# A change to a kernel

A Trainium2 kernel in Tile for eight cores. Each change is traced through the code before it is run; then its result is given, and at the end why.

## The inputs

From the reference program:

~~~python
kernel_name = 'mk_prb_d1_jaxref_r8_add70f'
~~~

The reference program's inputs, by name, type and shape, before any split over the cores:

~~~text
L0_attn_hidden_states: bfloat16 [4, 1024, 128]
L0_attn_W_q: bfloat16 [128, 128]
L0_attn_W_k: bfloat16 [128, 128]
L0_attn_W_v: bfloat16 [128, 128]
L0_attn_W_b: bfloat16 [128, 4]
L0_attn_conv_w_q: bfloat16 [128, 4]
L0_attn_conv_w_k: bfloat16 [128, 4]
L0_attn_conv_w_v: bfloat16 [128, 4]
L0_attn_fir_short_w: bfloat16 [4, 32, 3]
L0_attn_fir_long_w: bfloat16 [4, 32, 31]
L0_attn_W_fuse1: bfloat16 [512, 256]
L0_attn_b_fuse1: bfloat16 [256]
L0_attn_W_fuse2: bfloat16 [256, 16]
L0_attn_b_fuse2: bfloat16 [16]
L0_attn_others_log_tau: bfloat16 [4]
L0_attn_norm_w: bfloat16 [32]
L0_attn_W_o: bfloat16 [128, 128]
L0_ffn_Wgate: bfloat16 [128, 8]
L0_ffn_bgate: bfloat16 [8]
L0_ffn_W1: bfloat16 [8, 128, 256]
L0_ffn_b1: bfloat16 [8, 256]
L0_ffn_W2: bfloat16 [8, 128, 256]
L0_ffn_b2: bfloat16 [8, 256]
L0_ffn_Wg: bfloat16 [8, 256, 256]
L0_ffn_bg: bfloat16 [8, 256]
L0_ffn_Wl: bfloat16 [8, 256, 256]
L0_ffn_bl: bfloat16 [8, 256]
L0_ffn_W3: bfloat16 [8, 256, 128]
L0_ffn_b3: bfloat16 [8, 128]
~~~

## The kernel

This version passes the check below.

~~~python
import numpy as np
import ml_dtypes
import concourse.bass as bass
import concourse.tile as tile
from concourse import mybir
from concourse.libnrt import PhysicalAddress
from concourse.replica_groups import get_dma_mask_from_physical, logical_to_physical_core_id
BF = mybir.dt.bfloat16
F32 = mybir.dt.float32
ALU = mybir.AluOpType
AF = mybir.ActivationFunctionType
AX = mybir.AxisListType
POOL = mybir.EngineType.Pool
X = "L0_attn_hidden_states"
LEVELS = (2, 4, 8, 16, 32, 64)
HALO = 64
N = 512
def input_shard_spec():
    return {X: (("core_a", "core_b"), "hbm", None)}
def _consts():
    i = np.arange(128)
    r, c = i[:, None], i[None, :]
    blocks = {}
    blocks["ident"] = (r == c) * 1.0
    low = (r == c + 1) & (c % 2 == 0)
    blocks["m2l"] = low * 1.0
    blocks["m2u"] = low.T * 1.0
    for b in LEVELS:
        same = (r // (2 * b)) == (c // (2 * b))
        blocks["mu%d" % b] = (same & ((r // b) % 2 == 0) & ((c // b) % 2 == 1)) * 1.0
    blocks["mA"] = (c >= r) * 1.0
    hb = (r // 32) == (c // 32)
    blocks["bo"] = hb * 1.0
    blocks["bo2"] = hb * 2.0
    blocks["bo32"] = hb / 32.0
    blocks["ones"] = np.ones((128, 128))
    blocks["zero"] = np.zeros((128, 128))
    names = list(blocks)
    arr = np.concatenate([blocks[n] for n in names], axis=1).astype(ml_dtypes.bfloat16)
    return names, np.ascontiguousarray(arr)
def _route(arm, rank):
    me = int(arm) % 128
    base = arm.logical - arm.logical % 8
    phys = logical_to_physical_core_id(base + rank, arm.node_id_4)
    pa = PhysicalAddress.from_phys(phys, node_id=arm.node_id_4)
    return dict(pid=pa.pnc, routing_id=pa.rid, dma_engine_mask=get_dma_mask_from_physical(me, phys))
def kernel(tc, ins, outs):
    nc = tc.nc
    V, S, G, PE, SP = nc.vector, nc.scalar, nc.gpsimd, nc.tensor, nc.sync
    I = {k[3:]: v for k, v in ins.items()}
    x = ins[X]
    out = outs[0]
    names, arr = _consts()
    NCONST = arr.shape[1]
    cdram = nc.inline_tensor(arr, name="kconsts")
    from contextlib import ExitStack
    es = ExitStack()
    with es:
        cp = es.enter_context(tc.tile_pool(name="cp", bufs=1))
        wp = es.enter_context(tc.tile_pool(name="wp", bufs=2))
        psA = es.enter_context(tc.tile_pool(name="psA", bufs=4, space=bass.MemoryType.PSUM))
        psF = es.enter_context(tc.tile_pool(name="psF", bufs=3, space=bass.MemoryType.PSUM))
        psO = es.enter_context(tc.tile_pool(name="psO", bufs=1, space=bass.MemoryType.PSUM))
        dp = es.enter_context(tc.tile_pool(name="dp", bufs=1, space=bass.MemoryType.DRAM))
        def ct(name, shape, dt=BF):
            return cp.tile(shape, dt, name=name)
        def pa(dt=F32):
            return psA.tile([128, 512], dt, name="pa", tag="pa")
        def py_():
            return pa()[:, 0:256]
        def pf(dt=F32):
            return psF.tile([128, 512], dt, name="pf", tag="pf")
        x_h = ct("x_h", [HALO, 128])
        x_snd = ct("x_snd", [HALO, 128])
        recvS = ct("recvS", [128, 128])
        recv = ct("recv", [128, 8, 512])
        out_sb = ct("out_sb", [128, 4, 128])
        x_tm = ct("x_tm", [128, 4, 128])
        SP.dma_start(out=x_tm[:], in_=x[0].rearrange("(p t) d -> p t d", t=4))
        S.dma_start(out=x_snd[:], in_=x[0, 512 - HALO:512, :])
        G.memset(x_h[:].bitcast(F32), 0.0)
        G.memset(recvS[:].bitcast(F32), 0.0)
        G.memset(recv[:, 0:3].bitcast(F32), 0.0)
        V.memset(recv[:, 3:8].bitcast(F32), 0.0)
        ccm = es.enter_context(tc.collective(replica_groups=[list(range(8))], shared_outs=[x_h[:], recvS[:], recv[:]], sems=3))
        semH, semS, semO = ccm.sems
        epsb = ct("epsb", [128, 4], F32)
        for i, v in enumerate((1e-5, 2e-6, 1e-6, 0.0)):
            V.memset(epsb[:, i:i + 1], v)
        def rsqrt(dst, src, ei, tmp):
            n = src.shape[0]
            S.activation(tmp, src, AF.Ln, bias=epsb[0:n, ei:ei + 1])
            return S.activation(dst, tmp, AF.Exp, scale=-0.5)
        cb = ct("cb", [128, NCONST])
        idt = ct("idt", [128, 128])
        SP.dma_start(out=idt[:], in_=cdram[:, 0:128])
        C = {n: cb[:, i * 128:(i + 1) * 128] for i, n in enumerate(names)}
        ident = idt[:]
        C["ident"] = ident
        wqkv = ct("wqkv", [128, 3, 128])
        cw = ct("cw", [128, 3, 512])
        ld = ((0, "attn_W_q", "attn_conv_w_q"), (1, "attn_W_k", "attn_conv_w_k"), (2, "attn_W_v", "attn_conv_w_v"))
        for i, w, c in (ld[1], ld[0], ld[2]):
            SP.dma_start(out=wqkv[:, i, :], in_=I[w][:, :])
            S.dma_start(out=cw[:, i, :], in_=I[c][:, :].rearrange("c j -> (c j)").partition_broadcast(128))
            if i == 1:
                SP.dma_start(out=cb[:], in_=cdram[:, :])
        S.preload_act_table_set("natural_log_exp_and_others")
        wb = ct("wb", [128, 4])
        SP.dma_start(out=wb[:], in_=I["attn_W_b"][:, :])
        wgate = ct("wgate", [128, 8])
        SP.dma_start(out=wgate[:], in_=I["ffn_Wgate"][:, :])
        bgate = ct("bgate", [128, 8])
        SP.dma_start(out=bgate[:], in_=I["ffn_bgate"][:].partition_broadcast(128))
        fsw = ct("fsw", [128, 3])
        flw = ct("flw", [128, 31])
        SP.dma_start(out=fsw[:], in_=I["attn_fir_short_w"][:, :, :].rearrange("h c j -> (h c) j"))
        SP.dma_start(out=flw[:], in_=I["attn_fir_long_w"][:, :, :].rearrange("h c j -> (h c) j"))
        W1 = ct("W1", [128, 8, 256])
        W2 = ct("W2", [128, 8, 256])
        Wg = ct("Wg", [128, 8, 2, 256])
        Wl = ct("Wl", [128, 8, 2, 256])
        W3 = ct("W3", [128, 8, 2, 128])
        b3 = ct("b3", [8, 128])
        wf1 = ct("wf1", [128, 4, 256])
        wf2 = ct("wf2", [128, 2, 16])
        bf2 = ct("bf2", [128, 16])
        ltau = ct("ltau", [128, 4])
        nw = ct("nw", [128, 1])
        wo = ct("wo", [128, 128])
        brow = ct("brow", [66, 128])
        def load_ffn(lo, hi):
            SP.dma_start(out=W1[:, lo:hi], in_=I["ffn_W1"][lo:hi].rearrange("e h f -> h e f"))
            SP.dma_start(out=W2[:, lo:hi], in_=I["ffn_W2"][lo:hi].rearrange("e h f -> h e f"))
            for Wt, n in ((Wg, "Wg"), (Wl, "Wl"), (W3, "W3")):
                SP.dma_start(out=Wt[:, lo:hi].rearrange("h e k f -> h (e k) f"), in_=I["ffn_" + n][lo:hi].rearrange("e (k h) f -> h (e k) f", h=128))
        for i, n in enumerate(("b1", "b2", "bg", "bl")):
            SP.dma_start(out=brow[16 * i:16 * i + 16, :], in_=I["ffn_" + n][:, :].rearrange("e (k f) -> (e k) f", f=128))
        SP.dma_start(out=brow[64:66, :], in_=I["attn_b_fuse1"][:].rearrange("(k f) -> k f", f=128))
        SP.dma_start(out=ltau[:], in_=I["attn_others_log_tau"][:].partition_broadcast(128))
        load_ffn(0, 2)
        SP.dma_start(out=wf1[:], in_=I["attn_W_fuse1"][:, :].rearrange("(k p) f -> p k f", p=128))
        SP.dma_start(out=wf2[:], in_=I["attn_W_fuse2"][:, :].rearrange("(k p) f -> p k f", p=128))
        SP.dma_start(out=bf2[:], in_=I["attn_b_fuse2"][:].partition_broadcast(128))
        load_ffn(2, 5)
        for h in range(4):
            SP.dma_start(out=nw[32 * h:32 * h + 32, :], in_=I["attn_norm_w"][:].rearrange("(c o) -> c o", o=1))
        SP.dma_start(out=wo[:], in_=I["attn_W_o"][:, :])
        SP.dma_start(out=b3[:], in_=I["ffn_b3"][:, :])
        load_ffn(5, 8)
        for arm in tc.SwitchCoreId([POOL], n=128):
            rank = arm.logical % 8
            if rank % 2 == 0:
                ccm.remote_dma(x_h[:], x_snd[:], remote_sem=semH, **_route(arm, rank + 1))
            else:
                src = logical_to_physical_core_id(arm.logical - 1, arm.node_id_4)
                ne = bin(get_dma_mask_from_physical(src, int(arm) % 128)).count("1")
                ccm.wait_inc(semH, ne, acquire=[x_h[:]])
        st = ct("st", [128, 5, 6], F32)
        mv = ct("mv", [128, 5, 2], F32)
        rstd = ct("rstd", [128, 5], F32)
        for t in range(4):
            V.bn_stats(st[:, t], x_tm[:, t, :])
            V.bn_aggr(mv[:, t], st[:, t])
        lnv = ct("lnv", [128, 5], F32)
        rsqrt(rstd[:, 0:4], mv[:, 0:4, 1], 0, lnv[:, 0:4])
        xn = ct("xn", [128, 5, 128])
        for t in range(4):
            V.tensor_scalar(xn[:, t], x_tm[:, t, :], mv[:, t, 0:1], rstd[:, t:t + 1], ALU.subtract, ALU.mult)
        wf = ct("wf", [128, 3, 4, 128])
        for i in (1, 0, 2):
            V.tensor_mul(wf[:, i], wqkv[:, i, :].unsqueeze(1).to_broadcast([128, 4, 128]),
                         cw[:, i, :].rearrange("p (c j) -> p j c", j=4))
        hst = V.bn_stats(st[0:HALO, 4], x_h[:])
        V.bn_aggr(mv[0:HALO, 4], st[0:HALO, 4])
        hexp = rsqrt(rstd[0:HALO, 4:5], mv[0:HALO, 4:5, 1], 0, lnv[0:HALO, 4:5])
        with tc.issue_after(hexp.ins):
            spre = S.preload_act_table_set("silu_and_others")
        V.tensor_scalar(xn[0:HALO, 4], x_h[:], mv[0:HALO, 4, 0:1], rstd[0:HALO, 4:5], ALU.subtract, ALU.mult)
        xnT = ct("xnT", [128, HALO + N])
        xT = ct("xT", [128, N])
        px = pf(BF)
        for t in range(4):
            PE.transpose(px[:, t * 128:(t + 1) * 128], x_tm[:, t], ident)
        S.copy(xT[:].rearrange("d (p t) -> d t p", t=4), px[:].rearrange("d (t p) -> d t p", t=4))
        pn = pa(BF)
        for t in range(4):
            PE.transpose(pn[:, t * 128:(t + 1) * 128], xn[:, t], ident)
        V.tensor_copy(xnT[:, HALO:].rearrange("d (p t) -> d t p", t=4), pn[:].rearrange("d (t p) -> d t p", t=4))
        ph = pa(BF)
        PE.transpose(ph[:, 0:HALO], xn[0:HALO, 4], ident[0:HALO, 0:HALO])
        V.tensor_copy(xnT[:, 0:HALO], ph[:, 0:HALO])
        xo = xnT[:, HALO:]
        po = psO.tile([128, 512], F32, name="po", tag="po")
        PE.matmul(po[:], lhsT=C["zero"], rhs=xo, start=True, stop=False, skip_group_check=True)
        def tok(ap, t):
            return ap.rearrange("c (p t) -> c t p", t=4)[:, t, :]
        p = pf()
        for t in range(4):
            PE.matmul(p[:, t * 8:(t + 1) * 8], lhsT=tok(xT[:], t), rhs=wgate[:], start=True, stop=True)
        p2 = pf()
        PE.matmul(p2[:, 0:8], lhsT=C["ones"], rhs=wgate[:], start=True, stop=True)
        csg = ct("csg", [128, 8], F32)
        V.tensor_copy(csg[:], p2[:, 0:8])
        bgf = ct("bgf", [128, 8], F32)
        V.tensor_copy(bgf[:], bgate[:])
        gt = ct("gt", [128, 4, 8], F32)
        V.tensor_mul(gt[:], csg[:].unsqueeze(1).to_broadcast([128, 4, 8]), mv[:, 0:4, 0:1].to_broadcast([128, 4, 8]))
        V.tensor_tensor(gt[:], p[:, 0:32].rearrange("p (t e) -> p t e", t=4), gt[:], ALU.subtract)
        V.tensor_mul(gt[:], gt[:], rstd[:, 0:4].unsqueeze(2).to_broadcast([128, 4, 8]))
        V.tensor_add(gt[:], gt[:], bgf[:].unsqueeze(1).to_broadcast([128, 4, 8]))
        m8 = ct("m8", [128, 4, 8], F32)
        for t in range(4):
            V.max(m8[:, t], gt[:, t])
        dd = ct("dd", [128, 4], F32)
        V.tensor_tensor(dd[:], m8[:, :, 0], m8[:, :, 1], ALU.subtract)
        with tc.issue_after(spre.ins):
            S.activation(dd[:], dd[:], AF.Tanh, scale=0.5)
        w2 = ct("w2", [128, 4], F32)
        V.tensor_scalar(w2[:], dd[:], -0.5, 0.5, ALU.mult, ALU.add)
        g1 = ct("g1", [128, 4, 8], F32)
        g2 = ct("g2", [128, 4, 8], F32)
        V.tensor_tensor(g1[:], gt[:], m8[:, :, 0:1].to_broadcast([128, 4, 8]), ALU.is_ge)
        V.tensor_tensor(g2[:], gt[:], m8[:, :, 1:2].to_broadcast([128, 4, 8]), ALU.is_ge)
        V.tensor_mul(g1[:], g1[:], dd[:].unsqueeze(2).to_broadcast([128, 4, 8]))
        V.tensor_mul(g2[:], g2[:], w2[:].unsqueeze(2).to_broadcast([128, 4, 8]))
        comb = ct("comb", [128, 4, 8])
        V.tensor_add(comb[:], g1[:], g2[:])
        combT = ct("combT", [8, N])
        p = pf(BF)
        for t in range(4):
            PE.transpose(p[0:8, t * 128:(t + 1) * 128], comb[:, t], ident)
        V.tensor_copy(combT[:].rearrange("e (p t) -> e t p", t=4), p[0:8, :].rearrange("e (t p) -> e t p", t=4))
        cdr = dp.tile([8, N], BF, name="cdr")
        SP.dma_start(out=cdr[:, :], in_=combT[:])
        cbc = ct("cbc", [128, 8, N])
        SP.dma_start(out=cbc[:], in_=cdr[:, :].partition_broadcast(128))
        for t in range(4):
            PE.matmul(po[:, t * 128:(t + 1) * 128], lhsT=tok(combT[:], t), rhs=b3[:], start=False, stop=False, skip_group_check=True)
        bT = ct("bT", [128, 66], F32)
        p = pf(BF)
        PE.transpose(p[:, 0:66], brow[:], ident[0:66, 0:66])
        V.tensor_copy(bT[:], p[:, 0:66])
        Uo = ct("Uo", [128, 6, 4, 4, 128])
        zer = [G.memset(Uo[:, li].bitcast(F32), 0.0) for li in range(6)]
        Yb = ct("Yb", [128, 5, 4, 4, 128])
        zer += [G.memset(Yb[:, li].bitcast(F32), 0.0) for li in range(5)]
        for z in zer:
            tc.add_manual_dep(z.ins, hst.ins.name, mybir.DependencyInfo(mybir.DependencyClass.Sync, mybir.DependencyReason.DATA))
        kT = ct("kT", [128, N])
        qT = ct("qT", [128, N])
        vT = ct("vT", [128, 32 + N])
        for i, dst in ((1, kT[:]), (0, qT[:]), (2, vT[:, 32:])):
            p = pa()
            for j in (3, 2, 1, 0):
                PE.matmul(p[:, 3 - j:], lhsT=wf[:, i, j], rhs=xnT[:, HALO:HALO - 3 + j + N], start=(j == 3), stop=False, skip_group_check=True)
            for j in (2, 1, 0):
                PE.matmul(p[:, 0:3 - j], lhsT=wf[:, i, j], rhs=xnT[:, HALO - 3 + j:HALO], start=False, stop=(j == 0), skip_group_check=True)
            S.activation(dst, p[:], AF.Silu)
        p = pa()
        for j in range(4):
            PE.matmul(p[:, 0:32], lhsT=wf[:, 2, j], rhs=xnT[:, HALO - 35 + j:HALO - 3 + j], start=(j == 0), stop=(j == 3))
        vsilu = S.activation(vT[:, 0:32], p[:, 0:32], AF.Silu)
        wbr = ct("wbr", [128, 4, 32])
        V.tensor_copy(wbr[:], wb[:].unsqueeze(2).to_broadcast([128, 4, 32]))
        p = pa()
        PE.matmul(p[:], lhsT=wbr[:].rearrange("p h c -> p (h c)"), rhs=xo, start=True, stop=True)
        sb = ct("sb", [128, N])
        thb = ct("thb", [128, N], F32)
        with tc.issue_after(vsilu.ins):
            S.activation(thb[:], p[:], AF.Tanh, scale=0.5)
            pre = S.preload_act_table_set("natural_log_exp_and_others")
            tc.keep_in_program_order(pre)
        V.tensor_scalar(thb[:], thb[:], 1.0, 1e-18, ALU.add, ALU.max)
        sqk = ct("sqk", [128, N])
        sqq = ct("sqq", [128, N])
        V.tensor_mul(sqk[:], kT[:], kT[:])
        V.tensor_mul(sqq[:], qT[:], qT[:])
        kp = ct("kp", [128, N])
        qn = ct("qn", [128, N])
        vp = ct("vp", [128, N])
        rk = ct("rk", [128, N])
        rq = ct("rq", [128, N])
        tmp_rk = ct("tmp_rk", [128, N], F32)
        tmp_rq = ct("tmp_rq", [128, N], F32)
        itau = ct("itau", [128, 4], F32)
        with tc.issue_after(pre.ins):
            p = pa()
            PE.matmul(p[:], lhsT=C["bo2"], rhs=sqk[:], start=True, stop=True)
            rsqrt(rk[:], p[:], 1, tmp_rk[:])
            S.activation(thb[:], thb[:], AF.Ln)
            S.activation(sb[:], thb[:], AF.Exp, scale=0.5)
            p = pa()
            PE.matmul(p[:], lhsT=C["bo"], rhs=sqq[:], start=True, stop=True)
            rsqrt(rq[:], p[:], 2, tmp_rq[:])
            last_exp = S.activation(itau[:], ltau[:], AF.Exp, scale=-1.0)
        V.tensor_mul(rk[:], rk[:], sb[:])
        V.tensor_mul(kp[:], kT[:], rk[:])
        V.tensor_mul(vp[:], vT[:, 32:], sb[:])
        V.tensor_mul(qn[:], qT[:], rq[:])
        TTT = ct("TTT", [128, 4, 1152])
        def Tv(h, w):
            return TTT[:, h, 512 * w:512 * w + 512].rearrange("p (t j) -> p t j", t=4)
        def upd(h, b):
            q = 512 + b
            v = TTT[:, h, 0:2 * q].rearrange("p (w q) -> p w q", w=2)[:, :, 0:512]
            return v.rearrange("p w (n two b) -> p w n two b", two=2, b=b)[:, :, :, 0, :]
        nM = ct("nM", [128, 4, 4, 128])
        AT = ct("AT", [128, 4, 4, 128])
        def bct(ap):
            return ap.unsqueeze(1).to_broadcast([128, 4, ap.shape[-1]])
        def halves(ap, b, which):
            return ap.rearrange("p t (n two b) -> p t n two b", two=2, b=b)[:, :, :, which, :]
        def mask_half(ap, b, which):
            m = ap.rearrange("p (n two b) -> p n two b", two=2, b=b)[:, :, which, :]
            return m.unsqueeze(1).to_broadcast([128, 4, 128 // (2 * b), b])
        i2 = names.index("m2l")
        m2lu = cb[:, i2 * 128:(i2 + 2) * 128]
        for h in range(4):
            hs = slice(32 * h, 32 * h + 32)
            p = pa()
            for t in range(4):
                ts = slice(128 * t, 128 * t + 128)
                PE.matmul(p[:, ts], lhsT=kp[hs, ts], rhs=kp[hs, ts], start=True, stop=True)
            S.activation(nM[:, h].rearrange("p t j -> p (t j)"), p[:], AF.Copy, scale=-1.0)
            V.tensor_mul(TTT[:, h, 0:1024].rearrange("p (w t j) -> p w t j", w=2, t=4),
                         nM[:, h].unsqueeze(1).to_broadcast([128, 2, 4, 128]),
                         m2lu.rearrange("p (w j) -> p w j", w=2).unsqueeze(2).to_broadcast([128, 2, 4, 128]))
            V.tensor_add(TTT[:, h, 0:1024].rearrange("p (n j) -> p n j", n=8), TTT[:, h, 0:1024].rearrange("p (n j) -> p n j", n=8),
                         ident.unsqueeze(1).to_broadcast([128, 8, 128]))
            for li, b in enumerate(LEVELS[:2]):
                V.tensor_mul(halves(Uo[:, li, h], b, 1), halves(nM[:, h], b, 1), mask_half(C["mu%d" % b], b, 1))
        for li, b in enumerate(LEVELS):
            if li >= 2:
                for h in range(4):
                    G.tensor_mul(halves(Uo[:, li, h], b, 1), halves(nM[:, h], b, 1), mask_half(C["mu%d" % b], b, 1))
        B = ct("B", [128, 4, 4, 64])
        for src, o in ((kp, 32), (vp, 0)):
            p = pa(BF)
            for t in range(4):
                PE.transpose(p[:, t * 128:(t + 1) * 128], src[:, t * 128:(t + 1) * 128], ident)
            S.copy(B[:, :, :, o:o + 32], p[:].rearrange("p (t h d) -> p t h d", t=4, h=4))
        Kt = ct("Kt", [128, 4, 128])
        G.tensor_copy(Kt[:].rearrange("p t (h d) -> p t h d", h=4), B[:, :, :, 32:64])
        def two(ap, b, which):
            return ap.rearrange("p (n two b) -> p n two b", two=2, b=b)[:, :, which, :]
        def mg_y(li, h):
            b = LEVELS[li]
            py = py_()
            yv = py.rearrange("p (t n b) -> p t n b", t=4, b=b)
            for t in range(4):
                PE.matmul(yv[:, t], lhsT=Uo[:, li, h, t], rhs=two(Tv(h, 0)[:, t], b, 0), start=True, stop=True)
            S.copy(halves(Yb[:, li, h], b, 0), yv)
        def mg_z(li, h):
            b = LEVELS[li]
            last = b == 32
            Y = Yb[:, li, h]
            pz = pa()
            pv = pz[:].rearrange("p (w t n b) -> p w t n b", w=2, t=4, b=b)
            for t in range(4):
                if not last:
                    PE.matmul(pv[:, 0, t], lhsT=Tv(h, 1)[:, t], rhs=two(Y[:, t], b, 0), start=True, stop=True)
                PE.matmul(pv[:, 1, t], lhsT=Y[:, t], rhs=two(Tv(h, 1)[:, t], b, 1), start=True, stop=True)
            if last:
                V.tensor_add(halves(Tv(h, 1), b, 1), halves(Tv(h, 1), b, 1), pv[:, 1])
            else:
                u = upd(h, b)
                V.tensor_add(u, u, pz[:].rearrange("p (w n b) -> p w n b", w=2, b=b))
        units = [(li, h) for li in range(5) for h in range(4)]
        mg_y(*units[0])
        for i in range(len(units)):
            if i + 1 < len(units):
                mg_y(*units[i + 1])
            mg_z(*units[i])
        Ysb = ct("Ysb", [128, 4, 4, 64])
        R = ct("R", [128, 4, 4, 64])
        Ud = ct("Ud", [128, 4, 128])
        Wn = ct("Wn", [128, 4, 128])
        def uw_y(h):
            py = py_()
            pv = py.rearrange("p (t d) -> p t d", t=4)
            for t in range(4):
                PE.matmul(pv[:, t], lhsT=Tv(h, 1)[:, t], rhs=B[:, t, h], start=True, stop=True)
            S.copy(Ysb[:, h], pv)
        def uw_z(h):
            pz = pa()
            zv = pz[:, 0:256].rearrange("p (t d) -> p t d", t=4)
            for t in range(4):
                PE.matmul(zv[:, t], lhsT=Uo[:, 5, h, t], rhs=Ysb[:, h, t], start=True, stop=True)
            V.tensor_add(R[:, h], B[:, :, h], zv)
        def uw_u(h):
            hs = slice(32 * h, 32 * h + 32)
            pu = pa()
            uv = pu[:, 0:256].rearrange("p (t d) -> p t d", t=4)
            for t in range(4):
                PE.matmul(uv[:, t], lhsT=Tv(h, 1)[:, t], rhs=R[:, h, t], start=True, stop=True)
            V.tensor_copy(Ud[:, :, hs], uv[:, :, 0:32])
            S.activation(Wn[:, :, hs], uv[:, :, 32:64], AF.Copy, scale=-1.0)
        uw_y(0)
        for h in range(4):
            if h + 1 < 4:
                uw_y(h + 1)
            uw_z(h)
            if h:
                uw_u(h - 1)
        uw_u(3)
        for h in range(4):
            hs = slice(32 * h, 32 * h + 32)
            p = pa()
            for t in range(4):
                ts = slice(128 * t, 128 * t + 128)
                PE.matmul(p[:, ts], lhsT=kp[hs, ts], rhs=qn[hs, ts], start=True, stop=True)
            V.tensor_mul(AT[:, h], p[:].rearrange("p (t j) -> p t j", t=4), bct(C["mA"]))
        Gt = ct("Gt", [128, 4, 128])
        Nt = ct("Nt", [128, 4, 128])
        p = pa()
        for t in range(4):
            PE.matmul(p[:, t * 128:(t + 1) * 128], lhsT=Wn[:, t], rhs=Kt[:, t], start=True, stop=False)
            PE.matmul(p[:, t * 128:(t + 1) * 128], lhsT=ident, rhs=ident, start=False, stop=True)
        V.tensor_mul(Gt[:], p[:].rearrange("p (t j) -> p t j", t=4), bct(C["bo"]))
        p = pa()
        for t in range(4):
            PE.matmul(p[:, t * 128:(t + 1) * 128], lhsT=Kt[:, t], rhs=Ud[:, t], start=True, stop=True)
        V.tensor_mul(Nt[:], p[:].rearrange("p (t j) -> p t j", t=4), bct(C["bo"]))
        SPt = [None]
        xs = ct("SP1", [128, 256])
        p = pa()
        PE.matmul(p[:, 0:128], lhsT=Gt[:, 0], rhs=ident, start=True, stop=True)
        S.copy(xs[:, 128:256], p[:, 0:128])
        V.tensor_copy(xs[:, 0:128], Nt[:, 0])
        SPt.append(xs)
        for t in range(1, 4):
            w = 256 if t < 3 else 128
            xs2 = ct("SP%d" % (t + 1), [128, 256])
            p = pa()
            PE.matmul(p[:, 0:w], lhsT=Gt[:, t], rhs=SPt[t][:, 0:w], start=True, stop=True)
            V.tensor_add(xs2[:, 0:128], p[:, 0:128], Nt[:, t])
            if t < 3:
                S.copy(xs2[:, 128:256], p[:, 128:256])
            SPt.append(xs2)
        Send = SPt[4][:, 0:128]
        for arm in tc.SwitchCoreId([POOL], n=128):
            rank = arm.logical % 8
            if rank % 2 == 0:
                r = _route(arm, rank + 1)
                ccm.remote_dma(recvS[:], Send, remote_sem=semS, **r)
            else:
                src = logical_to_physical_core_id(arm.logical - 1, arm.node_id_4)
                ne = bin(get_dma_mask_from_physical(src, int(arm) % 128)).count("1")
                ccm.wait_inc(semS, ne, acquire=[recvS[:]])
        qt = ct("qt", [128, N])
        p = pa()
        for t in range(4):
            for h in range(4):
                PE.matmul(p[32 * h:32 * h + 32, t * 128:(t + 1) * 128], lhsT=Wn[:, t, 32 * h:32 * h + 32], rhs=AT[:, h, t], start=True, stop=True, tile_position=(0, 32 * h))
        V.tensor_add(qt[:], qn[:], p[:])
        qp = ct("qp", [128, N])
        V.tensor_copy(qp[:, 0:128], qt[:, 0:128])
        p = pa()
        for t in range(1, 4):
            PE.matmul(p[:, t * 128:(t + 1) * 128], lhsT=SPt[t][:, 128:256], rhs=qt[:, t * 128:(t + 1) * 128], start=True, stop=True)
        S.copy(qp[:, 128:512], p[:, 128:512])
        pd = pa()
        PE.matmul(pd[:], lhsT=C["zero"], rhs=qn[:], start=True, stop=False, skip_group_check=True)
        for t in range(4):
            ts = slice(128 * t, 128 * t + 128)
            for h in range(4):
                PE.matmul(pd[32 * h:32 * h + 32, ts], lhsT=Ud[:, t, 32 * h:32 * h + 32], rhs=AT[:, h, t], start=False, stop=False, tile_position=(0, 32 * h), skip_group_check=True)
            if t:
                PE.matmul(pd[:, ts], lhsT=SPt[t][:, 0:128], rhs=qt[:, ts], start=False, stop=False, skip_group_check=True)
        PE.matmul(pd[:], lhsT=recvS[:], rhs=qp[:], start=False, stop=True, skip_group_check=True)
        dT = ct("dT", [128, N])
        S.activation(dT[:], pd[:], AF.Copy, scale=float(2.0 ** -0.5))
        dg = ct("dg", [128, 34, 128])
        for lo, n, w in [(31, 3, fsw)] + [(j, min(4, 31 - j), flw[:, j:31]) for j in range(0, 31, 4)]:
            V.tensor_mul(dg[:, lo:lo + n], ident.unsqueeze(1).to_broadcast([128, n, 128]),
                         w[:, 0:n].unsqueeze(2).to_broadcast([128, n, 128]))
        fl = ct("fl", [128, N])
        fs = ct("fs", [128, N])
        p = pf()
        for j in range(3):
            PE.matmul(p[:], lhsT=dg[:, 31 + j], rhs=vT[:, 32 - 2 + j:32 - 2 + j + N], start=(j == 0), stop=(j == 2))
        S.copy(fs[:], p[:])
        p = pf()
        for j in range(31):
            PE.matmul(p[:], lhsT=dg[:, j], rhs=vT[:, 2 + j:2 + j + N], start=(j == 0), stop=(j == 30))
        S.copy(fl[:], p[:])
        def bias(i, e, f):
            c = 16 * i + 2 * e + f
            return bT[:, c:c + 1]
        zz = {}
        ss = {}
        def pick(late):
            return pa() if late else pf()
        def ffn_x(e, late=False):
            z = wp.tile([128, 2, N], BF, name="z")
            zz[e] = z
            for f in range(2):
                fsl = slice(f * 128, (f + 1) * 128)
                p1 = pick(late)
                PE.matmul(p1[:], lhsT=W1[:, e, fsl], rhs=xo, start=True, stop=True)
                x1 = wp.tile([128, N], BF, name="x1")
                S.activation(x1[:], p1[:], AF.Identity, bias=bias(0, e, f))
                p2 = pick(late)
                PE.matmul(p2[:], lhsT=W2[:, e, fsl], rhs=xo, start=True, stop=True)
                V.scalar_tensor_tensor(z[:, f], p2[:], bias(1, e, f), x1[:], ALU.add, ALU.mult)
        def ffn_g(e, after, late=False):
            z = zz[e]
            for f in range(2):
                fsl = slice(f * 128, (f + 1) * 128)
                p1 = pf()
                for k in range(2):
                    PE.matmul(p1[:], lhsT=Wg[:, e, k, fsl], rhs=z[:, k], start=(k == 0), stop=(k == 1))
                sg = wp.tile([128, N], BF, name="sg")
                with tc.issue_after(after.ins):
                    act = S.activation(sg[:], p1[:], AF.Silu, bias=bias(2, e, f))
                sc = wp.tile([128, N], BF, name="sc", bufs=4)
                G.tensor_mul(sc[:], sg[:], cbc[:, e])
                ss[e, f] = sc
            return act
        def ffn_l(e, late=False):
            z = zz[e]
            oo = wp.tile([128, 2, N], BF, name="oo")
            for f in range(2):
                fsl = slice(f * 128, (f + 1) * 128)
                p2 = pick(late)
                for k in range(2):
                    PE.matmul(p2[:], lhsT=Wl[:, e, k, fsl], rhs=z[:, k], start=(k == 0), stop=(k == 1))
                V.scalar_tensor_tensor(oo[:, f], p2[:], bias(3, e, f), ss[e, f][:], ALU.add, ALU.mult)
            for t in range(4):
                for f in range(2):
                    PE.matmul(po[:, t * 128:(t + 1) * 128], lhsT=tok(oo[:, f], t), rhs=W3[:, e, f], start=False, stop=False, skip_group_check=True)
        EA, EB = 3, 6
        ffn_x(0)
        for e in range(EA):
            last_silu = ffn_g(e, last_exp)
            if e + 1 < EA:
                ffn_x(e + 1)
            ffn_l(e)
        hid = ct("hid", [128, 2, N])
        for f in range(2):
            p = pa()
            for k, r in enumerate((xo, fs[:], fl[:], dT[:])):
                PE.matmul(p[:], lhsT=wf1[:, k, f * 128:(f + 1) * 128], rhs=r, start=(k == 0), stop=(k == 3))
            with tc.issue_after(last_silu.ins):
                gel = S.activation(hid[:, f], p[:], AF.Gelu, bias=bT[:, 64 + f:65 + f])
        p = pa()
        for t in range(4):
            for f in range(2):
                PE.matmul(p[:, t * 16:(t + 1) * 16], lhsT=hid[:, f, t * 128:(t + 1) * 128], rhs=wf2[:, f], start=(f == 0), stop=(f == 1))
        lg = ct("lg", [128, 4, 4, 4], F32)
        V.tensor_add(lg[:].rearrange("p t h j -> p t (h j)"), p[:, 0:64].rearrange("p (t c) -> p t c", t=4), bct(bf2[:]))
        zt = ct("zt", [128, 16, 4], F32)
        lgv = lg[:].rearrange("p t h j -> p (t h) j")
        V.tensor_mul(zt[:, :, 0:3].rearrange("p (t h) j -> p t h j", t=4), lg[:, :, :, 0:3],
                     itau[:].unsqueeze(1).unsqueeze(3).to_broadcast([128, 4, 4, 3]))
        mx = ct("mx", [128, 16], F32)
        V.tensor_reduce(mx[:], zt[:, :, 0:3], axis=AX.X, op=ALU.max)
        V.tensor_tensor(zt[:, :, 0:3], zt[:, :, 0:3], mx[:].unsqueeze(2).to_broadcast([128, 16, 3]), ALU.subtract)
        V.tensor_copy(zt[:, :, 3:4], lgv[:, :, 3:4])
        th = ct("th", [128, 16, 4], F32)
        S.activation(th[:], zt[:], AF.Tanh, scale=0.5)
        den = ct("den", [128, 16, 3], F32)
        ex = ct("ex", [128, 16, 3], F32)
        V.tensor_scalar(den[:], th[:, :, 0:3], -1.0, 1.0, ALU.mult, ALU.add)
        V.reciprocal(den[:], den[:])
        V.scalar_tensor_tensor(ex[:], th[:, :, 0:3], 1.0, den[:], ALU.add, ALU.mult)
        sm = ct("sm", [128, 16], F32)
        V.tensor_reduce(sm[:], ex[:], axis=AX.X, op=ALU.add)
        pr = ct("pr", [128, 16], F32)
        V.tensor_scalar(pr[:], th[:, :, 3], 0.5, 0.5, ALU.mult, ALU.add)
        pv_ = ct("pv_", [128, 16], F32)
        V.tensor_scalar(pv_[:], pr[:], 0.09, 0.9, ALU.mult, ALU.add)
        V.tensor_mul(pv_[:], pv_[:], pr[:])
        wgt = ct("wgt", [128, 16], F32)
        V.tensor_scalar(wgt[:], pv_[:], -1.0, 1.0, ALU.mult, ALU.add)
        V.reciprocal(sm[:], sm[:])
        V.tensor_mul(wgt[:], wgt[:], sm[:])
        pp = ct("pp", [128, 16, 4])
        V.tensor_mul(pp[:, :, 0:3], ex[:], wgt[:].unsqueeze(2).to_broadcast([128, 16, 3]))
        V.tensor_copy(pp[:, :, 3], pv_[:])
        ppr = ct("ppr", [128, 4, 4, 4, 32])
        for j in range(4):
            V.tensor_copy(ppr[:, j].rearrange("p t h c -> p (t h) c"), pp[:, :, j].unsqueeze(2).to_broadcast([128, 16, 32]))
        acc = ct("acc", [128, 4, N])
        for j, src in enumerate((fs[:], fl[:], dT[:], vT[:, 32:])):
            p = pa()
            for t in range(4):
                PE.matmul(p[:, t * 128:(t + 1) * 128], lhsT=ppr[:, j, t].rearrange("p h c -> p (h c)"), rhs=ident, start=True, stop=True)
            V.tensor_mul(acc[:, j], src, p[:])
        o = ct("o", [128, N])
        V.tensor_add(acc[:, 0], acc[:, 0], acc[:, 1])
        V.tensor_add(acc[:, 2], acc[:, 2], acc[:, 3])
        V.tensor_add(o[:], acc[:, 0], acc[:, 2])
        osq = ct("osq", [128, N])
        V.tensor_mul(osq[:], o[:], o[:])
        ffn_x(EA)
        for e in range(EA, EB):
            last_silu = ffn_g(e, gel)
            if e + 1 < EB:
                ffn_x(e + 1)
            ffn_l(e)
        p = pa()
        PE.matmul(p[:], lhsT=C["bo32"], rhs=osq[:], start=True, stop=True)
        orn = ct("orn", [128, N])
        tmp_orn = ct("tmp_orn", [128, N], F32)
        with tc.issue_after(last_silu.ins):
            pre2 = S.preload_act_table_set("natural_log_exp_and_others")
        with tc.issue_after(pre2.ins):
            orn_exp = rsqrt(orn[:], p[:], 0, tmp_orn[:])
        on = ct("on", [128, N])
        V.tensor_mul(on[:], o[:], orn[:])
        nwf = ct("nwf", [128, 1], F32)
        V.tensor_copy(nwf[:], nw[:])
        won = ct("won", [128, 128])
        V.tensor_scalar(won[:], wo[:], nwf[:], None, ALU.mult)
        ffn_x(EB, True)
        for e in range(EB, 8):
            ffn_g(e, orn_exp, True)
            if e + 1 < 8:
                ffn_x(e + 1, True)
            ffn_l(e, True)
        for t in range(4):
            PE.matmul(po[:, t * 128:(t + 1) * 128], lhsT=tok(on[:], t), rhs=won[:], start=False, stop=(t == 3), skip_group_check=True)
        V.tensor_add(out_sb[:].rearrange("p t d -> p (t d)"), x_tm[:].rearrange("p t d -> p (t d)"), po[:])
        for arm in tc.SwitchCoreId([POOL], n=128):
            rank = arm.logical % 8
            if rank:
                ccm.remote_dma(recv[:, rank, :], out_sb[:].rearrange("p t d -> p (t d)"), remote_sem=semO, **_route(arm, 0))
            else:
                tot = 0
                for r in range(1, 8):
                    src = logical_to_physical_core_id(arm.logical + r, arm.node_id_4)
                    tot += bin(get_dma_mask_from_physical(src, int(arm) % 128)).count("1")
                ccm.wait_inc(semO, tot, acquire=[recv[:]])
        of = out[:, :, :].rearrange("b s d -> (b s) d").rearrange("(r p t) d -> p r (t d)", r=8, t=4)
        SP.dma_start(out=of[:, 0, :], in_=out_sb[:].rearrange("p t d -> p (t d)"))
        SP.dma_start(out=of[:, 1:8, :], in_=recv[:, 1:8, :])
~~~

## The check

Each version is built for the chip and then run in the instruction-level simulator with its race detector on. The run must end, and the outputs must be finite and agree with the reference within bounds. A version can fail by a data race, a semaphore race, a deadlock, NaN or inf, wrong values, a read of memory that it has not written, or a refusal by the build. The simulator fills memory that was never written with NaN and refuses most reads of bytes that still belong to an earlier tile. Tile gives a tile its slot at its first write; tiles of one tag take their slots in the order in which the code first writes them, while other ready work may be reordered; a deadlock over slots is found when the kernel is built.

## Change 1, to the kernel above

~~~diff
--- before.py
+++ after.py
@@ -78,12 +78,18 @@
         x_tm = ct("x_tm", [128, 4, 128])
         SP.dma_start(out=x_tm[:], in_=x[0].rearrange("(p t) d -> p t d", t=4))
         S.dma_start(out=x_snd[:], in_=x[0, 512 - HALO:512, :])
+        wz = ct("wz", [128, 512])
+        V.memset(wz[:].bitcast(F32), 0.0)
         G.memset(x_h[:].bitcast(F32), 0.0)
         G.memset(recvS[:].bitcast(F32), 0.0)
         G.memset(recv[:, 0:3].bitcast(F32), 0.0)
         V.memset(recv[:, 3:8].bitcast(F32), 0.0)
         ccm = es.enter_context(tc.collective(replica_groups=[list(range(8))], shared_outs=[x_h[:], recvS[:], recv[:]], sems=3))
         semH, semS, semO = ccm.sems
+        S.preload_act_table_set("natural_log_exp_and_others")
+        po = psO.tile([128, 512], F32, name="po", tag="po")
+        for i in range(11):
+            PE.matmul(po[:], lhsT=wz[:, 0:128], rhs=wz[:], start=True, stop=True)
         epsb = ct("epsb", [128, 4], F32)
         for i, v in enumerate((1e-5, 2e-6, 1e-6, 0.0)):
             V.memset(epsb[:, i:i + 1], v)
@@ -102,10 +108,9 @@
         ld = ((0, "attn_W_q", "attn_conv_w_q"), (1, "attn_W_k", "attn_conv_w_k"), (2, "attn_W_v", "attn_conv_w_v"))
         for i, w, c in (ld[1], ld[0], ld[2]):
             SP.dma_start(out=wqkv[:, i, :], in_=I[w][:, :])
-            S.dma_start(out=cw[:, i, :], in_=I[c][:, :].rearrange("c j -> (c j)").partition_broadcast(128))
+            SP.dma_start(out=cw[:, i, :], in_=I[c][:, :].rearrange("c j -> (c j)").partition_broadcast(128))
             if i == 1:
                 SP.dma_start(out=cb[:], in_=cdram[:, :])
-        S.preload_act_table_set("natural_log_exp_and_others")
         wb = ct("wb", [128, 4])
         SP.dma_start(out=wb[:], in_=I["attn_W_b"][:, :])
         wgate = ct("wgate", [128, 8])
@@ -169,7 +174,7 @@
             V.tensor_scalar(xn[:, t], x_tm[:, t, :], mv[:, t, 0:1], rstd[:, t:t + 1], ALU.subtract, ALU.mult)
         wf = ct("wf", [128, 3, 4, 128])
         for i in (1, 0, 2):
-            V.tensor_mul(wf[:, i], wqkv[:, i, :].unsqueeze(1).to_broadcast([128, 4, 128]),
+            G.tensor_mul(wf[:, i], wqkv[:, i, :].unsqueeze(1).to_broadcast([128, 4, 128]),
                          cw[:, i, :].rearrange("p (c j) -> p j c", j=4))
         hst = V.bn_stats(st[0:HALO, 4], x_h[:])
         V.bn_aggr(mv[0:HALO, 4], st[0:HALO, 4])
@@ -186,12 +191,15 @@
         pn = pa(BF)
         for t in range(4):
             PE.transpose(pn[:, t * 128:(t + 1) * 128], xn[:, t], ident)
-        V.tensor_copy(xnT[:, HALO:].rearrange("d (p t) -> d t p", t=4), pn[:].rearrange("d (t p) -> d t p", t=4))
+        xd = xnT[:, HALO:].rearrange("d (p t) -> d t p", t=4)
+        V.tensor_copy(xd[:, 0:2], pn[:, 0:256].rearrange("d (t p) -> d t p", t=2))
+        S.copy(xd[:, 2:4], pn[:, 256:512].rearrange("d (t p) -> d t p", t=2))
+        for i in range(5):
+            PE.matmul(po[:], lhsT=xn[:, 3], rhs=wz[:], start=True, stop=True)
         ph = pa(BF)
         PE.transpose(ph[:, 0:HALO], xn[0:HALO, 4], ident[0:HALO, 0:HALO])
         V.tensor_copy(xnT[:, 0:HALO], ph[:, 0:HALO])
         xo = xnT[:, HALO:]
-        po = psO.tile([128, 512], F32, name="po", tag="po")
         PE.matmul(po[:], lhsT=C["zero"], rhs=xo, start=True, stop=False, skip_group_check=True)
         def tok(ap, t):
             return ap.rearrange("c (p t) -> c t p", t=4)[:, t, :]
@@ -250,40 +258,38 @@
         kT = ct("kT", [128, N])
         qT = ct("qT", [128, N])
         vT = ct("vT", [128, 32 + N])
-        for i, dst in ((1, kT[:]), (0, qT[:]), (2, vT[:, 32:])):
+        def proj(i, dst):
             p = pa()
             for j in (3, 2, 1, 0):
                 PE.matmul(p[:, 3 - j:], lhsT=wf[:, i, j], rhs=xnT[:, HALO:HALO - 3 + j + N], start=(j == 3), stop=False, skip_group_check=True)
             for j in (2, 1, 0):
                 PE.matmul(p[:, 0:3 - j], lhsT=wf[:, i, j], rhs=xnT[:, HALO - 3 + j:HALO], start=False, stop=(j == 0), skip_group_check=True)
-            S.activation(dst, p[:], AF.Silu)
-        p = pa()
-        for j in range(4):
-            PE.matmul(p[:, 0:32], lhsT=wf[:, 2, j], rhs=xnT[:, HALO - 35 + j:HALO - 3 + j], start=(j == 0), stop=(j == 3))
-        vsilu = S.activation(vT[:, 0:32], p[:, 0:32], AF.Silu)
-        wbr = ct("wbr", [128, 4, 32])
-        V.tensor_copy(wbr[:], wb[:].unsqueeze(2).to_broadcast([128, 4, 32]))
-        p = pa()
-        PE.matmul(p[:], lhsT=wbr[:].rearrange("p h c -> p (h c)"), rhs=xo, start=True, stop=True)
-        sb = ct("sb", [128, N])
-        thb = ct("thb", [128, N], F32)
-        with tc.issue_after(vsilu.ins):
-            S.activation(thb[:], p[:], AF.Tanh, scale=0.5)
-            pre = S.preload_act_table_set("natural_log_exp_and_others")
-            tc.keep_in_program_order(pre)
-        V.tensor_scalar(thb[:], thb[:], 1.0, 1e-18, ALU.add, ALU.max)
+            return S.activation(dst, p[:], AF.Silu)
         sqk = ct("sqk", [128, N])
         sqq = ct("sqq", [128, N])
-        V.tensor_mul(sqk[:], kT[:], kT[:])
-        V.tensor_mul(sqq[:], qT[:], qT[:])
         kp = ct("kp", [128, N])
         qn = ct("qn", [128, N])
         vp = ct("vp", [128, N])
         rk = ct("rk", [128, N])
         rq = ct("rq", [128, N])
+        sb = ct("sb", [128, N])
+        thb = ct("thb", [128, N], F32)
         tmp_rk = ct("tmp_rk", [128, N], F32)
         tmp_rq = ct("tmp_rq", [128, N], F32)
         itau = ct("itau", [128, 4], F32)
+        wbr = ct("wbr", [128, 4, 32])
+        V.tensor_copy(wbr[:], wb[:].unsqueeze(2).to_broadcast([128, 4, 32]))
+        proj(1, kT[:])
+        V.tensor_mul(sqk[:], kT[:], kT[:])
+        qsilu = proj(0, qT[:])
+        V.tensor_mul(sqq[:], qT[:], qT[:])
+        p = pa()
+        PE.matmul(p[:], lhsT=wbr[:].rearrange("p h c -> p (h c)"), rhs=xo, start=True, stop=True)
+        with tc.issue_after(qsilu.ins):
+            btanh = S.activation(thb[:], p[:], AF.Tanh, scale=0.5)
+        with tc.issue_after(btanh.ins):
+            pre = S.preload_act_table_set("natural_log_exp_and_others")
+        V.tensor_scalar(thb[:], thb[:], 1.0, 1e-18, ALU.add, ALU.max)
         with tc.issue_after(pre.ins):
             p = pa()
             PE.matmul(p[:], lhsT=C["bo2"], rhs=sqk[:], start=True, stop=True)
@@ -292,19 +298,14 @@
             S.activation(sb[:], thb[:], AF.Exp, scale=0.5)
             p = pa()
             PE.matmul(p[:], lhsT=C["bo"], rhs=sqq[:], start=True, stop=True)
-            rsqrt(rq[:], p[:], 2, tmp_rq[:])
-            last_exp = S.activation(itau[:], ltau[:], AF.Exp, scale=-1.0)
+            S.activation(itau[:], ltau[:], AF.Exp, scale=-1.0)
+            last_exp = rsqrt(rq[:], p[:], 2, tmp_rq[:])
         V.tensor_mul(rk[:], rk[:], sb[:])
         V.tensor_mul(kp[:], kT[:], rk[:])
-        V.tensor_mul(vp[:], vT[:, 32:], sb[:])
         V.tensor_mul(qn[:], qT[:], rq[:])
         TTT = ct("TTT", [128, 4, 1152])
         def Tv(h, w):
             return TTT[:, h, 512 * w:512 * w + 512].rearrange("p (t j) -> p t j", t=4)
-        def upd(h, b):
-            q = 512 + b
-            v = TTT[:, h, 0:2 * q].rearrange("p (w q) -> p w q", w=2)[:, :, 0:512]
-            return v.rearrange("p w (n two b) -> p w n two b", two=2, b=b)[:, :, :, 0, :]
         nM = ct("nM", [128, 4, 4, 128])
         AT = ct("AT", [128, 4, 4, 128])
         def bct(ap):
@@ -334,6 +335,13 @@
             if li >= 2:
                 for h in range(4):
                     G.tensor_mul(halves(Uo[:, li, h], b, 1), halves(nM[:, h], b, 1), mask_half(C["mu%d" % b], b, 1))
+        with tc.issue_after(last_exp.ins):
+            proj(2, vT[:, 32:])
+            p = pa()
+            for j in range(4):
+                PE.matmul(p[:, 0:32], lhsT=wf[:, 2, j], rhs=xnT[:, HALO - 35 + j:HALO - 3 + j], start=(j == 0), stop=(j == 3))
+            vsilu = S.activation(vT[:, 0:32], p[:, 0:32], AF.Silu)
+        V.tensor_mul(vp[:], vT[:, 32:], sb[:])
         B = ct("B", [128, 4, 4, 64])
         for src, o in ((kp, 32), (vp, 0)):
             p = pa(BF)
@@ -342,6 +350,15 @@
             S.copy(B[:, :, :, o:o + 32], p[:].rearrange("p (t h d) -> p t h d", t=4, h=4))
         Kt = ct("Kt", [128, 4, 128])
         G.tensor_copy(Kt[:].rearrange("p t (h d) -> p t h d", h=4), B[:, :, :, 32:64])
+        ATr = ct("ATr", [128, 4, 4, 128])
+        for h in range(4):
+            hs = slice(32 * h, 32 * h + 32)
+            p = pa()
+            for t in range(4):
+                ts = slice(128 * t, 128 * t + 128)
+                PE.matmul(p[:, ts], lhsT=kp[hs, ts], rhs=qn[hs, ts], start=True, stop=True)
+            S.copy(ATr[:, h].rearrange("p t j -> p (t j)"), p[:])
+            G.tensor_mul(AT[:, h], ATr[:, h], bct(C["mA"]))
         def two(ap, b, which):
             return ap.rearrange("p (n two b) -> p n two b", two=2, b=b)[:, :, which, :]
         def mg_y(li, h):
@@ -359,13 +376,12 @@
             pv = pz[:].rearrange("p (w t n b) -> p w t n b", w=2, t=4, b=b)
             for t in range(4):
                 if not last:
-                    PE.matmul(pv[:, 0, t], lhsT=Tv(h, 1)[:, t], rhs=two(Y[:, t], b, 0), start=True, stop=True)
+                    PE.matmul(pv[:, 0, t], lhsT=ident, rhs=two(Tv(h, 0)[:, t], b, 0), start=True, stop=False)
+                    PE.matmul(pv[:, 0, t], lhsT=Tv(h, 1)[:, t], rhs=two(Y[:, t], b, 0), start=False, stop=True)
                 PE.matmul(pv[:, 1, t], lhsT=Y[:, t], rhs=two(Tv(h, 1)[:, t], b, 1), start=True, stop=True)
-            if last:
-                V.tensor_add(halves(Tv(h, 1), b, 1), halves(Tv(h, 1), b, 1), pv[:, 1])
-            else:
-                u = upd(h, b)
-                V.tensor_add(u, u, pz[:].rearrange("p (w n b) -> p w n b", w=2, b=b))
+            V.tensor_add(halves(Tv(h, 1), b, 1), halves(Tv(h, 1), b, 1), pv[:, 1])
+            if not last:
+                S.copy(halves(Tv(h, 0), b, 0), pv[:, 0])
         units = [(li, h) for li in range(5) for h in range(4)]
         mg_y(*units[0])
         for i in range(len(units)):
@@ -404,13 +420,6 @@
             if h:
                 uw_u(h - 1)
         uw_u(3)
-        for h in range(4):
-            hs = slice(32 * h, 32 * h + 32)
-            p = pa()
-            for t in range(4):
-                ts = slice(128 * t, 128 * t + 128)
-                PE.matmul(p[:, ts], lhsT=kp[hs, ts], rhs=qn[hs, ts], start=True, stop=True)
-            V.tensor_mul(AT[:, h], p[:].rearrange("p (t j) -> p t j", t=4), bct(C["mA"]))
         Gt = ct("Gt", [128, 4, 128])
         Nt = ct("Nt", [128, 4, 128])
         p = pa()
@@ -471,20 +480,6 @@
         PE.matmul(pd[:], lhsT=recvS[:], rhs=qp[:], start=False, stop=True, skip_group_check=True)
         dT = ct("dT", [128, N])
         S.activation(dT[:], pd[:], AF.Copy, scale=float(2.0 ** -0.5))
-        dg = ct("dg", [128, 34, 128])
-        for lo, n, w in [(31, 3, fsw)] + [(j, min(4, 31 - j), flw[:, j:31]) for j in range(0, 31, 4)]:
-            V.tensor_mul(dg[:, lo:lo + n], ident.unsqueeze(1).to_broadcast([128, n, 128]),
-                         w[:, 0:n].unsqueeze(2).to_broadcast([128, n, 128]))
-        fl = ct("fl", [128, N])
-        fs = ct("fs", [128, N])
-        p = pf()
-        for j in range(3):
-            PE.matmul(p[:], lhsT=dg[:, 31 + j], rhs=vT[:, 32 - 2 + j:32 - 2 + j + N], start=(j == 0), stop=(j == 2))
-        S.copy(fs[:], p[:])
-        p = pf()
-        for j in range(31):
-            PE.matmul(p[:], lhsT=dg[:, j], rhs=vT[:, 2 + j:2 + j + N], start=(j == 0), stop=(j == 30))
-        S.copy(fl[:], p[:])
         def bias(i, e, f):
             c = 16 * i + 2 * e + f
             return bT[:, c:c + 1]
@@ -515,7 +510,7 @@
                 with tc.issue_after(after.ins):
                     act = S.activation(sg[:], p1[:], AF.Silu, bias=bias(2, e, f))
                 sc = wp.tile([128, N], BF, name="sc", bufs=4)
-                G.tensor_mul(sc[:], sg[:], cbc[:, e])
+                (V if e == 7 else G).tensor_mul(sc[:], sg[:], cbc[:, e])
                 ss[e, f] = sc
             return act
         def ffn_l(e, late=False):
@@ -530,8 +525,22 @@
             for t in range(4):
                 for f in range(2):
                     PE.matmul(po[:, t * 128:(t + 1) * 128], lhsT=tok(oo[:, f], t), rhs=W3[:, e, f], start=False, stop=False, skip_group_check=True)
-        EA, EB = 3, 6
+        EA, EB = 2, 5
         ffn_x(0)
+        dg = ct("dg", [128, 34, 128])
+        for lo, n, w in [(31, 3, fsw)] + [(j, min(4, 31 - j), flw[:, j:31]) for j in range(0, 31, 4)]:
+            V.tensor_mul(dg[:, lo:lo + n], ident.unsqueeze(1).to_broadcast([128, n, 128]),
+                         w[:, 0:n].unsqueeze(2).to_broadcast([128, n, 128]))
+        fl = ct("fl", [128, N])
+        fs = ct("fs", [128, N])
+        p = pf()
+        for j in range(3):
+            PE.matmul(p[:], lhsT=dg[:, 31 + j], rhs=vT[:, 32 - 2 + j:32 - 2 + j + N], start=(j == 0), stop=(j == 2))
+        S.copy(fs[:], p[:])
+        p = pf()
+        for j in range(31):
+            PE.matmul(p[:], lhsT=dg[:, j], rhs=vT[:, 2 + j:2 + j + N], start=(j == 0), stop=(j == 30))
+        S.copy(fl[:], p[:])
         for e in range(EA):
             last_silu = ffn_g(e, last_exp)
             if e + 1 < EA:
@@ -594,32 +603,30 @@
         V.tensor_add(o[:], acc[:, 0], acc[:, 2])
         osq = ct("osq", [128, N])
         V.tensor_mul(osq[:], o[:], o[:])
-        ffn_x(EA)
-        for e in range(EA, EB):
-            last_silu = ffn_g(e, gel)
-            if e + 1 < EB:
-                ffn_x(e + 1)
-            ffn_l(e)
-        p = pa()
-        PE.matmul(p[:], lhsT=C["bo32"], rhs=osq[:], start=True, stop=True)
-        orn = ct("orn", [128, N])
-        tmp_orn = ct("tmp_orn", [128, N], F32)
-        with tc.issue_after(last_silu.ins):
-            pre2 = S.preload_act_table_set("natural_log_exp_and_others")
-        with tc.issue_after(pre2.ins):
-            orn_exp = rsqrt(orn[:], p[:], 0, tmp_orn[:])
+        p = pa()
+        for t in range(4):
+            PE.matmul(p[:, 4 * t:4 * t + 4], lhsT=osq[:, t * 128:(t + 1) * 128], rhs=C["bo32"].rearrange("p (h c) -> p h c", c=32)[:, :, 0], start=True, stop=True)
+        ms = ct("ms", [128, 16], F32)
+        V.tensor_copy(ms[:], p[:, 0:16])
+        rms = ct("rms", [128, 16])
+        G.tensor_scalar(rms[:], ms[:], 1e-5, -0.5, ALU.add, ALU.pow)
+        rmsr = ct("rmsr", [128, 16, 32])
+        V.tensor_copy(rmsr[:], rms[:].unsqueeze(2).to_broadcast([128, 16, 32]))
+        orn = pa()
+        for t in range(4):
+            PE.matmul(orn[:, t * 128:(t + 1) * 128], lhsT=rmsr[:, 4 * t:4 * t + 4].rearrange("p h c -> p (h c)"), rhs=ident, start=True, stop=True)
         on = ct("on", [128, N])
         V.tensor_mul(on[:], o[:], orn[:])
         nwf = ct("nwf", [128, 1], F32)
         V.tensor_copy(nwf[:], nw[:])
         won = ct("won", [128, 128])
         V.tensor_scalar(won[:], wo[:], nwf[:], None, ALU.mult)
-        ffn_x(EB, True)
-        for e in range(EB, 8):
-            ffn_g(e, orn_exp, True)
+        ffn_x(EA)
+        for e in range(EA, 8):
+            ffn_g(e, gel)
             if e + 1 < 8:
-                ffn_x(e + 1, True)
-            ffn_l(e, True)
+                ffn_x(e + 1, e >= EB)
+            ffn_l(e, e >= EB)
         for t in range(4):
             PE.matmul(po[:, t * 128:(t + 1) * 128], lhsT=tok(on[:], t), rhs=won[:], start=False, stop=(t == 3), skip_group_check=True)
         V.tensor_add(out_sb[:].rearrange("p t d -> p (t d)"), x_tm[:].rearrange("p t d -> p (t d)"), po[:])
~~~

### Trace

1. The diff in order:
- New `wz` [128,512] bf16, memset on the vector engine.
- Table preload moved up, `po` allocated early, 11 matmuls of `wz` into it.
- `cw` loads go from `S` to `SP`; the `wf` products go to `G`.
- The `pn` evacuation is split between `V` and `S`; 5 more matmuls go into `po`.
- Projections become `proj`; v is computed late; `pre` follows `btanh`; `itau` precedes the `rq` rsqrt.
- `upd` is deleted. `AT` now comes from new `ATr` by `S.copy` and a `G` multiply, before the merge levels.
- `mg_z` adds an identity matmul and splits its evacuation.
- `dg`/`fs`/`fl` move after `ffn_x(0)`; `EA, EB = 2, 5`; e=7 gating goes to `V`.
- The output norm becomes `ms`, `rms`, `rmsr` and a PSUM `orn`.

2. Warm-up. `V.memset(wz[:].bitcast(F32), 0.0)` writes 256 words, all 1024 bytes, before the matmuls read them. Eleven matmuls of 0·0 write `po`, one 2 KiB bank. Could the later five inject garbage through `xn[:, 3]`? That lhsT is written by the `V.tensor_scalar` at t=3, and finite values times zero give 0. Then `PE.matmul(po[:], lhsT=C["zero"], rhs=xo, start=True...)` clears the bits and overwrites. All these are TensorE writes, and the Trainium skill's TensorE page says matmuls complete in program order. `psO` has one slot and one tile, so no slot wait arises.

3. `wf` on `G`: SBUF operands only, shape [128,4,128], one operand with a zero step and one with a step of 4 elements. The Pool queue also holds the halo switch. An odd rank waits there for `semH`; its even peer sends `x_snd`, which comes from a plain load and needs no data from the odd rank. The zero memsets wait on `hst`, a vector instruction that reads `x_h` and not `wf`. No cycle forms.

4. `pn` split. `xd[:, 0:2]` takes `pn` columns 0..255, `xd[:, 2:4]` columns 256..511; t=0,1 and t=2,3 cover all four tokens. `V` and `S` read one PSUM bank, which would collide if concurrent, but Tile orders any two engines on the same bank of a tensor. The SBUF destinations are disjoint 2-byte elements. `ph` still fills columns 0..63.

5. Projection order. `proj(1)` precedes `sqk`, `proj(0)` precedes `sqq`; `wbr` is copied before its matmul. The removed `keep_in_program_order(pre)`: could Ln run with the wrong table? `pre` is placed behind `btanh`, and Ln/Exp are placed behind `pre`; besides, the build puts a load before any activation that needs one. Readers of `itau` and `rq` follow their writers. `last_exp` is the Exp that `rsqrt` returns, and `proj(2)`'s Silu queues behind it.

6. v bytes. `vT[:, 32:]` and `vT[:, 0:32]` are written before `vp`, before the V transpose into `B`, and before `fs`/`fl`. `vp` reads `sb`, written by the earlier Exp. `pa` slots (4): the sequence bo2, bo, four `nM`, two v tiles, two transposes, four `ATr` has every reader dependent only on code-earlier work. The added edges also point backwards, so four slots cannot lock.

7. `AT`. For h=0, `kp[0:32]`, `qn[0:32]` fill a whole bank with four groups; h=3 uses partitions 96..127 and another `pa` tile. `S.copy` rounds to bf16, then `G` multiplies by a 0/1 mask: the same value as masking first. `G` sees no PSUM. `bct`, `C["mA"]` and `ATr` exist earlier; first readers of `AT` are the `qt` and `pd` matmuls.

8. `mg_z`, li=0, b=2: `pv` is w=2, t=4, n=32, b=2, totalling 512. For t=0 the identity matmul starts columns 0..63, the next adds to the same columns and stops, then `pv[:, 1, 0]` starts columns 256..319. Does that start wipe an open group? Its w=0 group is already complete; clearing bits keeps data. At t=3 the same holds. The old `upd` addressed w=0 even halves and, offset 512+b, w=1 odd halves; the new pair `halves(Tv(h, 1), b, 1)` and `halves(Tv(h, 0), b, 0)` names exactly these. Level b=16 (n=4) is alike; b=32 skips w=0 and copies nothing. The bank is read by `V` and `S` in turn under Tile.

9. Lookahead: `mg_y(1,0)` is written before `mg_z(0,3)` and needs `Tv(0,0)`, which `mg_z(0,0)` copied. The last, `mg_y(4,3)`, needs `mg_z(3,3)`, four units earlier. Closed.

10. FFN. With EA=2: x0, g0, x1, l0, g1, l1; then x2, and g/x/l through e=7. All eight experts run once. `z` has two slots: z2 takes z0's, freed by `ffn_l(0)`. At e=5 `ffn_x(6, True)` uses `pa`. `last_silu` (e=1) gates Gelu, which gates e≥2; no loop. `sc` at e=7 on `V` has both inputs in SBUF at partition 0. `dg` precedes its matmuls.

11. Norm. `osq` chunk t as lhsT gives tokens on partitions; rhs is column 0 of each block of `bo32`, [128,4], 1/32 for head h. `p[:, 4t:4t+4]` for t=0..3 fills 16 columns, each a one-shot group. `ms` goes to SBUF before `G.tensor_scalar(... ALU.add, ALU.pow)`, so Pool stays off PSUM; the base is ≥1e-5, so the power is finite. `rmsr` chunk against `ident` transposes to (h c) by token, matching `o`. `V.tensor_mul(on[:], o[:], orn[:])` has one PSUM input. The Trainium skill does not say whether Pool accepts `pow`; a residual risk.

12. SBUF space, rounded to 32 bytes. Through `x_tm` 11008; through `brow` 50816; through `xT` 57600; through `bT` 67808; `Uo` and `Yb` bring 112864; through `itau` 130624; through `Kt` 151104; through `dT` 164416; `dg`, `fs`, `fl` 175168; through `won` 193440; `wp` 16384 more: 209824. Change: +1024 `wz`, +4096 `ATr`, +64, +32, +1024, −1024 `orn`, −2048 `tmp_orn` = +3168. The new total is 212992, exactly 208 × 1024. The SBUF page gives 224 − 16 ≈ 208 KiB per partition, so it fits with nothing spare. PSUM stays 4+3+1 = 8 banks.

13. Remaining: the second and third exchanges are untouched, with each wait count matching one sender's mask. No even rank needs data from its odd peer before sending.

14. Weighing: no certain fault was found. The riskiest access is the split evacuation of the `pz` bank, closed by Tile's same-bank ordering and by `pv[:, 0, t]` stopping before `pv[:, 1, t]` starts. The remaining doubts are both about the build: the exact fit in SBUF and `pow` on Pool. The forecast is a pass.

Verdict before the run: it passes the check (chance of passing: 77 in 100).

### Result

The version was refused by the build.

~~~text
AssertionError: tensor_scalar on nc.gpsimd: op0=add and op1=pow must each be one of bypass, add, subtract, mult, max, min, is_equal, is_gt, is_ge, is_le, is_lt, the Pool engine's TENSOR_SCALAR op set (neuron-cc: NCC_IXCG966 "Instruction engine check failed (Pool)"; a bit-vector op pair is a Vector-engine-only form there, NCC_IBIR766). not_equal and the bit-vector ops run on nc.vector.tensor_scalar; divide, pow, mod and abs_max on neither engine's tensor_scalar
~~~

## Trying a fix

Step 11 left exactly this doubt. The message's `op1=pow` is `ALU.pow` in the `G.tensor_scalar` that writes `rms`; its NCC_IXCG966 list lacks pow, and the last clause refuses pow on the Vector engine too. ScalarE's `rsqrt`, whose `epsb` column 0 is 1e-5, supplies the same power in place.

~~~diff
--- before.py
+++ after.py
@@ -610,5 +610,5 @@
         V.tensor_copy(ms[:], p[:, 0:16])
         rms = ct("rms", [128, 16])
-        G.tensor_scalar(rms[:], ms[:], 1e-5, -0.5, ALU.add, ALU.pow)
+        rsqrt(rms[:], ms[:], 0, ms[:])
         rmsr = ct("rmsr", [128, 16, 32])
         V.tensor_copy(rmsr[:], rms[:].unsqueeze(2).to_broadcast([128, 16, 32]))
~~~

Ln with bias 1e-5, then Exp with scale -0.5, gives (ms + 1e-5) to the power -0.5 on operands that ScalarE may read. Table loads may now fall among the Silu calls, as they did around the old norm. Writing Ln back into `ms` adds no bytes, so step 12's total of 212992 stands. That exact fit is the main remaining risk, since the refusal came before allocation; a pass is more likely. Chance of passing: 77 in 100.

The patched version was refused by the build.

~~~text
ValueError: Not enough space for pool "wp" with 16 kb per partition, max_allocated=0 in MemoryType.SB. There was 15.84375 kb per partition left
Pool allocated at kernel.py:60
~~~

### A second try, on top of the first

The first fault is gone: the `pow` refusal no longer appears, and the SBUF fault that it hid now shows. Pool `wp` needs 16 kb per partition, from `z`, `x1`, `sg`, four `sc` and `oo`, and 15.84375 kb is left, so 160 bytes are missing. Step 12 counted 212992 bytes and took all of 208 KiB as free; the message leaves 212832. The change's 6240 bytes of new tiles, chiefly `ATr` with 4096 and `wz` with 1024, against 3072 dropped, set it off. A repair must free 160 bytes while keeping those tiles. `tmp_rq` takes 2048 and holds only the logarithm between one Ln and its Exp. `tmp_rk` has the same shape, and its Exp comes earlier on the same engine, so the second `rsqrt` can reuse it.

~~~diff
--- before.py
+++ after.py
@@ -276,5 +276,4 @@
         thb = ct("thb", [128, N], F32)
         tmp_rk = ct("tmp_rk", [128, N], F32)
-        tmp_rq = ct("tmp_rq", [128, N], F32)
         itau = ct("itau", [128, 4], F32)
         wbr = ct("wbr", [128, 4, 32])
@@ -300,5 +299,5 @@
             PE.matmul(p[:], lhsT=C["bo"], rhs=sqq[:], start=True, stop=True)
             S.activation(itau[:], ltau[:], AF.Exp, scale=-1.0)
-            last_exp = rsqrt(rq[:], p[:], 2, tmp_rq[:])
+            last_exp = rsqrt(rq[:], p[:], 2, tmp_rk[:])
         V.tensor_mul(rk[:], rk[:], sb[:])
         V.tensor_mul(kp[:], kT[:], rk[:])
~~~

Dropping 2048 bytes brings the total to 210944, which leaves `wp` 17.84375 kb for its 16. The new dependence makes the `rq` Ln wait for the `rk` Exp, which is written earlier and runs on ScalarE too, so it points backwards and closes no cycle. The remaining risk lies in what the two refusals hid: scheduling, races and values of the reordered kernel. None was found by reading, so a pass is likely. Chance of passing: 82 in 100.

The patched version passed the check.

The build now accepts the version and the check passes; the version was not run on a chip. The patch cures both faults. It gives up one part of the change, the norm's root off the scalar engine, and also the freedom to run the `rq` Ln before the `rk` Exp. Neither hunk was run without the `rsqrt` line. Space could also come from `TTT`, whose last 128 columns per head nothing uses once `upd` is deleted, 1024 bytes.

## Why change 1 failed

Two rules of the build decide the case. An op that the builder does not permit for an engine's instruction is refused as the instruction is traced, whatever its shapes or values; that rule comes from the first refusal. A pool must fit in the SBUF that the allocator has left; the second refusal shows that this is slightly less than the SBUF page's rounded 208 KiB. Before the change the root was an Ln and an Exp on the scalar engine, and the kernel took 209824 bytes, with 3008 to spare. The change's net 3168 exceeded that.

On a chip. The build refuses this version, so no program exists and nothing reaches a chip.

The trace in hindsight. Step 11 reached the deciding line, tested only its memory and the sign of its base, and left the op's legality as a residual risk. Step 14 then forecast a pass, with nothing printed before the run to support `pow` on Pool. The printed code gave a signal: this is the kernel's only pow and only `G.tensor_scalar`, replacing a working Ln/Exp path.

Step 12 adds up rightly, 209824 + 3168 = 212992 bytes, but its conclusion "it fits with nothing spare" is false. The page's figure is approximate, and the second refusal shows a shortfall. An exact fit against a rounded limit deserved more weight than a passing doubt in step 14.

Step 3 is false where it says that an odd rank waits on the Pool queue for `semH`. `ccm.wait_inc` executes nothing by default; later accesses to `x_h` wait. Its finding of no cycle stands. Step 13 is false where it says that each wait count matches one sender's mask: in the third exchange rank 0 waits for `tot`, the sum over its seven senders' masks. That exchange is unchanged, so the slip does not bear on either refusal.

To carry over. When a change brings the first use of an ALU op on an engine, as pow in a Pool `tensor_scalar` here, settle that the builder accepts that op there before weighing operands and ordering. Treat a space total that exactly meets a rounded limit as a likely refusal, and free some bytes first.
